# A change to a kernel

A Trainium2 kernel in raw Bass. Each change is traced through the code before it is run; then its result is given, and at the end why.

## The inputs

The reference program's inputs, by name, type and shape:

~~~text
x: float32 [1, 256, 1024]
ctx_4096: float32 [1, 4096, 1024]
L0_xattn_Wq: float32 [1024, 1024]
L0_xattn_bq: float32 [1024]
L0_xattn_Wk: float32 [1024, 1024]
L0_xattn_bk: float32 [1024]
L0_attn_Wq_down: float32 [1024, 128]
L0_attn_Wq_up: float32 [128, 1024]
L0_attn_Wq_rope: float32 [1024, 8192]
L0_attn_Wkv_down: float32 [1024, 128]
L0_attn_Wk_up: float32 [128, 1024]
L0_attn_Wv_up: float32 [128, 1024]
L0_attn_Wk_rope: float32 [1024, 64]
L0_attn_Wo: float32 [1024, 1024]
L0_ffn_W1: float32 [4096, 1024]
L0_ffn_b1: float32 [4096]
L0_ffn_W2: float32 [1024, 4096]
L0_ffn_b2: float32 [1024]
~~~

## The kernel

This version passes the check below. Parts that the changes do not touch are left out, as marked.

~~~python
import math
from contextlib import ExitStack
import concourse.bass as bass
from concourse import mybir
ALU = mybir.AluOpType
ACT = mybir.ActivationFunctionType
AX = mybir.AxisListType
F32 = mybir.dt.float32
F32R = mybir.dt.float32r
BF16 = mybir.dt.bfloat16
F16 = mybir.dt.float16
ds = bass.ds
P = 128
HALF = 512
CH = 4
# ... lines 16 to 20 left out
ROPE, HEAD, NHEADS, LATENT = 64, 8, 128, 128
GROUP = 4
SLOTS = 3
class Chain:
    def __init__(self, eng, sem, base=0):
        self.eng, self.sem, self.base, self.n = eng, sem, base, 0
# ... lines 27 to 32 left out
def product(pe, out, left, right, start, stop):
    (lh, ll), (rh, rl) = left, right
    pe.matmul(out, lh, rh, start=start, stop=False, skip_group_check=True)
    pe.matmul(out, lh, rl, start=False, stop=False, skip_group_check=True)
    return pe.matmul(out, ll, rh, start=False, stop=stop, skip_group_check=True)
def build(nc, x, ctx_in, Wq, bq, Wk, bk, Wqd, Wqu, Wqr, Wkvd, Wku, Wvu, Wkr, Wo, W1, b1, W2, b2, out):
    _, T, D = x.shape
    _, S, _ = ctx_in.shape
    F = W1.shape[0]
    QT, KT = T // P, D // P
    NCTX = S // HALF
    NF = F // P
    NG = NHEADS // GROUP
    GC = GROUP * ROPE
    assert T == 256 and D == 1024 and QT == 2 and KT == 8 and NCTX == 8 and NF == 32 and NG == 32
    assert Wqr.shape == (D, NHEADS * ROPE) and LATENT == P
    x_t = x.rearrange("a (t p) d -> p (a t) d", p=P)
    out_t = out.rearrange("a (t p) d -> p (a t) d", p=P)
    wq_t = Wq.rearrange("(p r) n -> p r n", r=KT)
    wk_t = Wk.rearrange("(p r) n -> p r n", r=KT)
    ctx_t = ctx_in.rearrange("a (c p t) d -> (a c) p t d", c=NCTX, t=CH)
    rope_t = Wqr.rearrange("(k p) n -> p k n", p=P)
# ... lines 55 to 62 stand in the diff
            return scope.enter_context(nc.sbuf_tensor(name, shape, dt))
        def sem(name):
            return top.enter_context(nc.semaphore(name))
        bank = [top.enter_context(nc.psum_tensor(f"bank{i}", [P, HALF], F32)) for i in range(8)]
        ring = [sb(top, f"ring{i}", [P, CH * D]) for i in range(2)]
# ... lines 68 to 74 stand in the diff
        mv = sb(top, "mv", [P, QT, 2])
        exp_table = sb(top, "exp_table", [P, 1])
        lnv = sb(top, "lnv", [P, 8, QT])
        act_all = sb(top, "act_all", [P, 4, KT, T], F32R)
        act_h = [act_all[:, i, :, :] for i in range(2)]
        act_l = [act_all[:, 2 + i, :, :] for i in range(2)]
        am1 = sb(top, "am1", [P, NF])
        am2 = sb(top, "am2", [P, KT * CH])
        ring_ready = [sem(f"ring_ready{i}") for i in range(2)]
        in_x = [sem(f"in_x{n}") for n in ("0a", "0b", "1")]
        in_bias, in_down, in_up = sem("in_bias"), sem("in_down"), sem("in_up")
# ... lines 86 to 88 left out
        COLS = [slice(h * HALF, (h + 1) * HALF) for h in range(2)]
        out_done = sem("out_done")
# ... lines 91 to 109 left out
        def layernorm_part(dve, n, t, j):
            link = Chain(dve, ln_chain, (n * QT + t) * LN_LINKS + j)
            link(dve.bn_stats(stats[:, t, j, :], xr[:, t, j * HALF:(j + 1) * HALF]))
        def layernorm_close(dve, n, t):
# ... lines 114 to 116 left out
            link(dve.tensor_scalar(lnv[:, 3, t:t + 1], mv[:, t, 1:2], EPS, -0.5, ALU.add, ALU.mult))
# ... lines 118 to 120 left out
        def layernorm_factor(dve, n, t):
# ... lines 122 to 127 left out
            link(dve.scalar_tensor_tensor(out=rstd, in0=w, scalar=1.5, in1=r, op0=ALU.add, op1=ALU.mult))
# ... lines 129 to 134 left out
        def y_row_act(act, n, t, h, ynat):
            act.wait_ge(ln_shift, n * QT + t + 1)
            act.activation(ynat[:, t, COLS[h]], xr[:, t, COLS[h]], ACT.Identity, scale=lnv[:, 6, t:t + 1],
                           bias=shift_row(t)).then_inc(y_act, 1)
        def y_row_dve(dve, n, t, h, ynat):
            dve.tensor_scalar(ynat[:, t, COLS[h]], xr[:, t, COLS[h]], mv[:, t, 0:1], lnv[:, 6, t:t + 1],
# ... lines 141 to 163 left out
        with xs:
            WT_h = [sb(xs, f"xa_WT_h{i}", [P, KT, HALF], F32R) for i in range(2)]
            WT_l = [sb(xs, f"xa_WT_l{i}", [P, KT, HALF], F32R) for i in range(2)]
            scores = sb(xs, "scores", [P, QT, S])
            ynat = scores[:, :, 0:D]
# ... lines 169 to 172 left out
            panel = [sb(xs, f"panel{i}", [P, D]) for i in range(2)]
# ... lines 174 to 186 left out
            IN_Q, IN_SCORES, IN_ATTEND = 8, 3, 2
            BEFORE_ATTEND = IN_Q + IN_SCORES * NCTX
# ... lines 189 to 194 left out
            def w1_rows(n):
                return w1_n[ds(n, 1)].rearrange("a p d -> p (a d)")
            def scores_panels(i, b):
                at = IN_SCORES * b
                return [(i * 6 + (IN_Q + at + p), (at + p) % 2, i * 3 + (IN_Q + at + p) // 2) for p in range(IN_SCORES)]
# ... lines 200 to 202 left out
            def query_sync(sp):
                for h in range(2):
                    sp.dma_start(xr[:, 0, COLS[h]], x_t[:, 0, COLS[h]]).then_inc(in_x[h], 16)
                sp.dma_start(xr[:, 1, :], x_t[:, 1, :]).then_inc(in_x[2], 16)
# ... lines 207 to 232 left out
            def main_q(pe, c, jj, between=None):
# ... lines 234 to 236 left out
                for k in range(KT):
                    pe.wait_ge(tb_lo, YT + KT * c + k + 1)
                    last = product(pe, bank[4 + v % 4][:, 0:T],
# ... lines 240 to 244 left out
            def query_tensor(pe):
# ... lines 246 to 255 left out
                    last.then_inc(tb_ready, 1)
                landed(pe, 0, USE_WQ)
                for k in range(KT):
# ... lines 259 to 265 stand in the diff
                    if k in (4, 5):
                        turn(1, k - 4)
                main_q(pe, 0, 0, first_turns)
# ... lines 269 to 276 left out
                def wk_products(i, c):
# ... lines 278 to 280 left out
                    for j in range(CH):
# ... lines 282 to 286 left out
                        last = product(pe, bank[4 + v % 4][:, 0:T],
# ... lines 288 to 295 left out
                for r in range(KT):
                    last = product(pe, bank[0][0:1, 0:T], (bk_h[:, r:r + 1], bk_l[:, r:r + 1]),
# ... lines 298 to 315 left out
                                turn_context(i - i0)
                            if (i, c) != (0, 0):
                                wk_products(i, c)
# ... lines 319 to 325 stand in the diff
                    y_row_act(act, 0, 0, h, ynat)
                layernorm_root(act, 0, 1)
                y_row_act(act, 0, 1, 1, ynat)
# ... lines 329 to 331 left out
                def high_q(r):
                    act.wait_ge(ob_ready, r + 1)
                    act.activation(act_h[1][:, r, :], bank[4 + r % 4][:, 0:T], ACT.Identity,
                                   bias=bqc[:, r:r + 1]).then_inc(ob_hi, 1)
# ... lines 336 to 338 left out
                    for j in range(CH):
                        act.activation(nat_h(c)[:, j, :], raw(c)[:, j, :], ACT.Copy).then_inc(wk_hi, 1)
                for kk in range(YT):
# ... lines 342 to 348 stand in the diff
                    if k % 2:
                        high_q(k // 2)
                high_wk(0)
# ... lines 352 to 361 left out
            def query_vector(dve):
# ... lines 363 to 380 left out
                def low_q(r):
                    dve.wait_ge(ob_hi, r + 1)
                    dve.scalar_tensor_tensor(out=act_l[1][:, r, :], in0=bank[4 + r % 4][:, 0:T],
                                             scalar=bqc[:, r:r + 1], in1=f32(act_h[1][:, r, :]),
                                             op0=ALU.add, op1=ALU.subtract).then_inc(ob_lo, 1)
# ... lines 386 to 396 left out
                dve.tensor_tensor(bk_l[:, :], bkc[:, :], f32(bk_h[:, :]), ALU.subtract).then_inc(bk_split, 1)
                dve.wait_ge(b1_ready, 1)
                dve.tensor_copy(b1c[:, :], bank[7][:, 0:NF]).then_inc(a_misc, 1)
# ... lines 400 to 433 left out
                    eng.wait_ge(n_hi, c1 * CH + (j + 1))
                    eng.tensor_tensor(nat_l(b)[:, j, :], raw(b)[:, j, :], f32(nat_h(b)[:, j, :]), ALU.subtract).then_inc(done, 1)
            sb_ready, sb_hi, sb_lo = sem("sb_ready"), sem("sb_hi"), sem("sb_lo")
# ... lines 437 to 446 stand in the diff
                with sp.Fori(0, NCTX // 2 - 1) as i:
                    for b in range(2):
                        load_panels(i, b, (0, 1))
                        sp.wait_ge(sb_ready, i * (2 * KT) + KT * (b + 1))
                        load(sp, b, raw(b), ctx_t[ds(i * 2 + (b + 2), 1)].rearrange("a p t d -> p (a t) d"))
# ... lines 452 to 458 left out
            def scores_tensor(pe, first_turn):
# ... lines 460 to 465 left out
                def step(c, b, n_next, ahead, first_turn=None):
                    if ahead:
                        landed(pe, 1 - b, n_next)
                    for k in range(KT):
                        if ahead:
# ... lines 471 to 476 left out
                        for kk in (2 * (k % 4), 2 * (k % 4) + 1):
# ... lines 478 to 480 left out
                            last = product(pe, sbank[:, :],
# ... lines 482 to 494 left out
            def scores_scalar(act, first_exps, first_turned):
# ... lines 496 to 499 left out
                def scores_out(c, b, t):
                    act.wait_ge(s_ready, c * 2 + (2 + t + 1))
                    act.activation(scores[:, t, ds(c * HALF, HALF)], bank[4 + 2 * b + t][:, :],
                                   ACT.Identity, bias=qbk[:, t:t + 1]).then_inc(s_out, 1)
# ... lines 504 to 526 left out
            def scores_vector(dve, first_low):
# ... lines 528 to 531 left out
                def panel_maximum(i, b, p):
                    c = i * 2 + b
                    out = (am2[:, ds(c * 2, 1)], am2[:, ds(c * 2 + 1, 1)], am1[:, ds(c + IN_Q, 1)])[p]
                    maximum_panel(dve, scores_panels(i, b)[p][1], scores_panels(i, b)[p][2], out)
                def scores_maximum(c, t):
                    dve.wait_ge(s_out, c * 2 + (SBANKS + t + 1))
                    dve.tensor_reduce(cmax[:, t, ds(c, 1)], scores[:, t, ds(c * HALF, HALF)],
# ... lines 539 to 548 left out
                def shift(t):
                    dve.wait_ge(s_max, 2 * (NCTX - 1) + t + 1)
                    link(dve.tensor_reduce(rmax[:, t:t + 1], cmax[:, t, :], axis=AX.X, op=ALU.max, negate=True))
                    dve.tensor_scalar_mul(nbias[:, t:t + 1], rmax[:, t:t + 1], float(D) ** -0.5).then_inc(nb_ready, 1)
                for k in range(4, KT):
                    low(0, k, k + 1)
                for q in range(6, IN_Q):
# ... lines 556 to 572 left out
            with at:
                prob = [sb(at, f"prob{i}", [P, QT, HALF]) for i in range(2)]
# ... lines 575 to 581 left out
                att_chain = sem("att_chain")
                ATT_LINKS = 6
                SECOND_TURN_AT = (2, 0)
# ... lines 585 to 592 stand in the diff
                    with sp.Fori(0, NCTX // 2 - 1) as i:
                        for b in range(2):
                            load_panels(i, b, (0, 1))
                            sp.wait_ge(n_dve, i * 4 + 2 * (b + 1))
                            sp.wait_ge(n_pool, i * 4 + 2 * (b + 1))
                            load(sp, b, raw(b), ctx_t[ds(i * 2 + (b + 2), 1)].rearrange("a p t d -> p (a t) d"))
# ... lines 599 to 606 left out
                def attend_tensor(pe):
# ... lines 608 to 622 left out
                    def values(b, t, q, h, start, stop):
                        return product(pe, bank[4 + 2 * q + h][:, :],
                                       (pt_h[b][:, t, q * P:(q + 1) * P], pt_l[b][:, t, q * P:(q + 1) * P]),
                                       (nat_h(b)[:, t, h * HALF:(h + 1) * HALF],
                                        nat_l(b)[:, t, h * HALF:(h + 1) * HALF]), start, stop)
# ... lines 628 to 644 left out
                    def step(c, b, ahead, end=False):
                        if ahead:
# ... lines 647 to 671 left out
                def attend_scalar(act):
                    def exp(c1, b, q):
                        act.activation(prob[b][:, q, :], scores[:, q, ds(c1 * HALF, HALF)], ACT.Exp,
                                       bias=nbias[:, q:q + 1], scale=float(D) ** -0.5,
                                       accum_out=sums[:, q, ds(c1, 1)]).then_inc(p_ready, 1)
# ... lines 677 to 718 left out
                def attend_vector(dve):
# ... lines 720 to 727 left out
                    def maxima(i, b):
                        c = i * 2 + b
                        outs = [am2[:, ds(c * 2 + (NCTX * 2 + j), 1)] for j in range(2)]
                        for (_, buf, uses), o in zip(attend_panels(i, b), outs):
                            maximum_panel(dve, buf, uses, o)
                    def first_low(q):
                        dve.wait_ge(pt_hi, q + 1)
                        own = slice(q * P, (q + 1) * P)
                        dve.tensor_tensor(pt_l[0][:, :, own], bank[q][:, :].rearrange("p (t k) -> p t k", t=CH),
                                          f32(pt_h[0][:, :, own]), ALU.subtract).then_inc(pt_lo, 1)
# ... lines 738 to 756 left out
                    link(dve.tensor_reduce(den[:, :], sums[:, :, :], axis=AX.X, op=ALU.add))
                    link(dve.reciprocal(rden[:, :], den[:, :]))
                    def add_attention(q, h):
                        dve.wait_ge(pv_done, NCTX + 1 + (1 + h if q else 0))
                        link(dve.scalar_tensor_tensor(
                            out=xr[:, q, h * HALF:(h + 1) * HALF], in0=bank[4 + 2 * q + h][:, :],
                            scalar=rden[:, q:q + 1], in1=xr[:, q, h * HALF:(h + 1) * HALF],
                            op0=ALU.mult, op1=ALU.add))
# ... lines 765 to 781 left out
        inl1, mag1 = sb(top, "inl1", [P, KT]), sb(top, "mag1", [P, KT])
        inl2, mag2, unmag2 = (sb(top, n, [P, NF]) for n in ("inl2", "mag2", "unmag2"))
        colmax1, colmax2 = sb(top, "colmax1", [P, KT]), sb(top, "colmax2", [P, NF])
        sw1, rw1 = sb(top, "sw1", [P, NF]), sb(top, "rw1", [P, NF])
        sw2, rw2, rowmax2 = (sb(top, n, [P, KT]) for n in ("sw2", "rw2", "rowmax2"))
        sx2 = sb(top, "sx2", [P, T])
        rows_q = sb(top, "rows_q", [P, 4, T])
        sx1, rsx = (rows_q[:, i, :] for i in range(2))
        stage = [sb(top, f"stage{i}", [P, T]) for i in range(2)]
        rowc = sb(top, "rowc", [P, 3, QT])
        onat = sb(top, "onat", [P, QT, D])
        oT = onat[:, :, :].rearrange("p t d -> p (t d)").rearrange("p (k q) -> p k q", k=KT)
        ml = ExitStack()
        with ml:
# ... lines 796 to 846 left out
            SHIFT = 10.0 * math.log(2.0)
            filled, cleared, perm = sem("filled"), sem("cleared"), sem("perm")
            with ExitStack() as pr:
# ... lines 850 to 855 left out
                def spread_keys(sp, b):
                    sp.dma_start(f32(kmix[0:ROPE, b * GROUP:(b + 1) * GROUP, :]),
                                 f32(krope[0:ROPE, 1, :]).unsqueeze(1).to_broadcast([ROPE, GROUP, T])).then_inc(k_spread, 16)
# ... lines 859 to 867 left out
                def content_gpsimd(pool):
# ... lines 869 to 873 left out
                    for b in range(QBUF):
                        pool.tensor_copy(kmix[96:100, b * GROUP:(b + 1) * GROUP, :],
                                         ident[96:100, 96:100].unsqueeze(2).to_broadcast([GROUP, GROUP, T])).then_inc(cleared, 1)
# ... lines 877 to 881 left out
                def content_tensor(pe):
# ... lines 883 to 908 left out
                    for kt in range(QT):
                        for h in range(2):
                            pe.matmul(bank[2 * kt + h][:, :], ckv[:, kt * P:(kt + 1) * P],
                                      up_v[:, h * HALF:(h + 1) * HALF], start=True, stop=True).then_inc(v_ready, 1)
# ... lines 913 to 989 left out
            RSQRT = float(HEAD + ROPE) ** -0.5
# ... lines 991 to 1011 left out
            def add_parts(eng, tile):
                o = oT[:, tile, :]
                outputs_landed(eng, tile)
                eng.tensor_tensor(o, part(tile, 0), part(tile, 1), ALU.add).then_inc(o_sum, 1)
                eng.wait_ge(o_sum, tile * 2 + 1)
                eng.tensor_tensor(o, o, part(tile, 2), ALU.add).then_inc(o_sum, 1)
# ... lines 1018 to 1038 left out
            def ot_low(dve, tiles):
                dve.wait_ge(ot_hi, ot_part_of(tiles[-1]) + 1)
                own = slice(tiles[0], tiles[-1] + 1)
# ... lines 1042 to 1059 left out
            with ExitStack() as hd:
# ... lines 1061 to 1077 left out
                def heads_sync(sp):
                    def content(g):
# ... lines 1080 to 1088 left out
                        own = slice(b * GROUP, (b + 1) * GROUP)
# ... lines 1090 to 1139 left out
                def heads_tensor(pe):
                    def rope_q(g, pair, k0):
# ... lines 1142 to 1146 left out
                        if k0 == 0 and g == 0:
                            pe.wait_ge(v_lo, pair + 1)
                        elif k0 == 0:
                            pe.wait_ge(q_cp, (g - 1) * 2 + pair + 1)
                            pe.wait_ge(q_lo, (g - 1) * GROUP + 2 * (pair + 1))
# ... lines 1152 to 1293 left out
                def heads_scalar(act):
# ... lines 1295 to 1298 left out
                    def high_q(g, pair):
                        if not valid(g):
                            return
                        act.wait_ge(q_ready, g * 2 + pair + 1)
# ... lines 1303 to 1305 left out
                        act.activation(qmix[b][0:ROPE, h + 1, :], bank[pair][ROPE:P, 0:T], ACT.Copy).then_inc(q_cp, 1)
                        act.activation(qrope[b][ROPE:P, h + 1, :], bank[pair][ROPE:P, 0:T], ACT.Copy).then_inc(q_hi, 1)
                    def max_rows(g):
# ... lines 1309 to 1311 left out
                        act.activation(qmix[g % QBUF][96:100, :, :],
                                       bank[2][0:GROUP, 0:T].unsqueeze(1).to_broadcast([GROUP, GROUP, T]), ACT.Copy,
                                       bias=SHIFT / RSQRT).then_inc(m_row, 1)
# ... lines 1315 to 1363 left out
                def heads_vector(dve, link):
# ... lines 1365 to 1369 left out
                    def low_q(g, pair):
                        if not valid(g):
                            return
                        dve.wait_ge(q_hi, g * GROUP + 2 * (pair + 1))
                        for s in range(2):
                            h = 2 * pair + s
                            own, other = slice(s * ROPE, (s + 1) * ROPE), slice((1 - s) * ROPE, (2 - s) * ROPE)
                            dve.tensor_tensor(qrope[g % QBUF][other, h, :], bank[pair][own, 0:T], f32(qrope[g % QBUF][own, h, :]),
# ... lines 1378 to 1387 left out
                    for g in range(FIRST, NG):
# ... lines 1389 to 1408 left out
                        if g % 2 == 1 and LATE + (g + 1) // 2 < NF:
# ... lines 1410 to 1413 left out
                    dve.wait_ge(w1_max, NF - LATE)
# ... lines 1415 to 1421 left out
                    for q in range(QT):
                        own = own_rows(q)
                        dve.reciprocal(rsum[:, own], part(LAST, 3)[:, own]).then_inc(o_rec, 1)
                        dve.wait_ge(o_sum, LAST * 2 + 2 * (q + 1))
                        dve.wait_ge(o_rec, LAST + 1 + q)
                        dve.tensor_tensor(oT[:, LAST, own], oT[:, LAST, own], rsum[:, own], ALU.mult).then_inc(o_norm, 1)
                        ot_low_last(dve, q)
                def heads_gpsimd(pool):
                    def values():
                        for kt in range(QT):
                            for h in range(2):
                                r = by_head(vrest[:, kt, h * HALF:(h + 1) * HALF])
# ... lines 1434 to 1455 left out
                    for q in range(QT):
                        own = own_rows(q)
                        o = oT[:, LAST, own]
                        pool.tensor_tensor(o, part(LAST, 0)[:, own], part(LAST, 1)[:, own], ALU.add).then_inc(o_sum, 1)
                        pool.wait_ge(o_sum, LAST * 2 + 2 * q + 1)
                        pool.tensor_tensor(o, o, part(LAST, 2)[:, own], ALU.add).then_inc(o_sum, 1)
        ff = ExitStack()
        with ff:
            hT = sb(ff, "hT", [P, NF, T])
            yT, ym = hT[:, 0:KT, :], hT[:, KT:2 * KT, :]
            runmax, absh = sb(ff, "runmax", [P, T]), sb(ff, "absh", [P, 2, CH, T])
            rnd = [sb(ff, f"rnd{i}", [P, HALF]) for i in range(4)]
            W_all = sb(ff, "W_all", [P, 4, KT, HALF], F32R)
# ... lines 1469 to 1483 left out
            hp_ready, h_scaled, hm, ab_ready, r_max = (sem(n) for n in ("hp_ready", "h_scaled", "hm", "ab_ready", "r_max"))
            NW1 = NF // CH
# ... lines 1486 to 1502 left out
            def spread_factors(pe, n):
                pe.wait_ge(row_factor, n + 1)
                for i, out in enumerate((bank[4][:, T:2 * T], bank[5][:, 0:T])[:n + 1]):
                    for t in range(QT):
                        last = pe.transpose(out[:, t * P:(t + 1) * P], rowc[:, 1 + i, t:t + 1].to_broadcast([P, P]), ident[:, :])
# ... lines 1508 to 1511 left out
            NQ = F // D
            q2_chain, q2_b, q2_hi, q2_lo = (sem(n) for n in ("q2_chain", "q2_b", "q2_hi", "q2_lo"))
# ... lines 1514 to 1520 stand in the diff
            EVEN_AT = ((), (), (), (), (), (0,), (), ())
            V_h, V_l = W_h[0], W_l[0]
# ... lines 1523 to 1538 stand in the diff
                def clear(a):
                    pe.matmul(bank[a][:, :], zero[:, 0:P], zero[:, :], start=True, stop=False, skip_group_check=True)
                def turn_tile(b, k):
                    for j in range(CH):
                        last = pe.transpose(bank[k % 4][:, j * P:(j + 1) * P], raw(b)[:, j, k * P:(k + 1) * P], ident[:, :])
                    last.then_inc(j_ready, 1)
# ... lines 1545 to 1550 stand in the diff
                            turn(1, 1, k)
                        elif k < KT - LAG:
                            if first is None:
                                turn(c, b, k + LAG)
                        elif ahead:
# ... lines 1556 to 1558 left out
                        if first == 0 and k == 0:
                            pe.wait_ge(b_lo, 4 + (NW1 + 1) * KT - 1)
                        elif first == 0 and k == KT - 1:
# ... lines 1562 to 1585 stand in the diff
                    last.then_inc(y_turned, 1)
                def warm(count):
                    for _ in range(count):
                        clear(7)
                pe.wait_ge(h_scaled, CH + NF - 1)
# ... lines 1591 to 1595 left out
                pe.wait_ge(h_scaled, CH + NF)
                warm(5)
                pe.wait_ge(r_max, NF + 1)
# ... lines 1599 to 1607 left out
                step(1, 1, 0, True, first=1)
                with pe.Fori(1, NQ - 1) as i:
                    for b in range(2):
# ... lines 1611 to 1616 stand in the diff
                    if j == 0:
                        landed(act, b, n)
                    act.activation(raw(b)[:, j, :], raw(b)[:, j, :], ACT.Copy,
                                   scale=rw2[:, CH * b + j:CH * b + j + 1]).then_inc(t2_ready, 1)
                def high(c1, k):
                    act.wait_ge(j_rnd, c1 * KT + (4 + k + 1))
                    act.wait_ge(j_done, c1 * KT + (k + 1))
                    act.activation(V_h[:, k, :], rnd[k % 4][:, :], ACT.Copy).then_inc(j_hi, 1)
                def shifted_h(nq, k, count=4):
                    n = nq * KT + k
                    tile = hT[:, ds(n, 1), :].rearrange("p a q -> p (a q)")
                    act.wait_ge(q2_chain, n + count)
                    act.activation(tile, tile, ACT.Identity, bias=mag2[:, ds(n, 1)]).then_inc(q2_b, 1)
                def high_h(nq, k):
                    n = nq * KT + k
                    act.wait_ge(q2_b, n + 1)
                    act.activation(hq_h[:, ds(n, 1), :].rearrange("p a q -> p (a q)"),
                                   hT[:, ds(n, 1), :].rearrange("p a q -> p (a q)"), ACT.Identity,
                                   bias=unmag2[:, ds(n, 1)]).then_inc(q2_hi, 1)
# ... lines 1636 to 1648 left out
                def step(c, b, n1, nq, more, first=None):
                    ahead = n1 is not None
                    for k in range(KT):
# ... lines 1652 to 1654 left out
                        if more and b == 1:
                            high_h(nq + 1, k)
# ... lines 1657 to 1663 left out
                        elif ahead:
                            high(c + 1, k + LAG - KT)
                        if more and b == 0:
                            shifted_h(nq + 1, k)
                            for j in () if first == 0 else EVEN_AT[k]:
                                scale_rows(c + 2, 0, n1 + 1, j)
                        if b == 1 and ahead and first is None and k < CH - 1:
                            scale_rows(c + 1, 0, n1, k + 1)
                step(0, 0, USE_W2, 0, True, first=0)
                step(1, 1, USE_W2 + 1, 0, True, first=1)
                with act.Fori(1, NQ - 1) as i:
                    for b in range(2):
# ... lines 1676 to 1684 stand in the diff
                    pool.wait_ge(j_hi, c1 * KT + (k + 1))
                    pool.tensor_tensor(V_l[:, k, :], rnd[k % 4][:, :], f32(V_h[:, k, :]), ALU.subtract).then_inc(j_lo, 1)
# ... lines 1687 to 1692 stand in the diff
                row_factors(dve, link, 1)
                def tile(x, n):
                    return x[:, ds(n, 1), :].rearrange("p a q -> p (a q)")
                def scaled(n, inverse):
                    dve.tensor_tensor(tile(hT, n), tile(hT, n), inverse, ALU.mult).then_inc(q2_chain, 1)
                def low_h(n):
                    dve.wait_ge(q2_hi, n + 1)
                    dve.scalar_tensor_tensor(out=tile(hq_l, n), in0=tile(hT, n), scalar=mag2[:, ds(n, 1)],
                                             in1=f32(tile(hq_h, n)), op0=ALU.subtract, op1=ALU.subtract).then_inc(q2_lo, 1)
                def rounded(c1, k, nq):
                    dve.wait_ge(j_ready, c1 * KT + (k + 1))
                    dve.wait_ge(j_lo, c1 * KT + (k + 1))
                    m = mag2[:, ds(nq * KT + k, 1)]
                    dve.tensor_scalar(rnd[k % 4][:, :], bank[k % 4][:, :], m, m, ALU.add, ALU.subtract).then_inc(j_rnd, 1)
# ... lines 1707 to 1716 left out
                def step(c, b, nq, ahead, more, first=None):
                    for k in range(KT):
                        if first == 0:
                            rounded(1, k, 0)
                        elif k < KT - LAG:
                            if first is None:
                                rounded(c, k + LAG, nq)
                        elif ahead:
                            rounded(c + 1, k + LAG - KT, nq + b)
                        if more and b == 0:
                            scaled(nq * KT + (KT + k), rsx[:, :])
                        elif more:
                            low_h(nq * KT + (KT + k))
                step(0, 0, 0, True, True, first=0)
                step(1, 1, 0, True, True, first=1)
                with dve.Fori(1, NQ - 1) as i:
                    for b in range(2):
                        step(i * 2 + b, b, i, True, True)
                step(NCH - 2, 0, NQ - 1, True, False)
                step(NCH - 1, 1, NQ - 1, False, False)
                dve.wait_ge(sx_copied, 2)
                def unscaled_outputs(tiles):
                    for r in tiles:
                        dve.scalar_tensor_tensor(out=yo[:, r, :], in0=bank[4 + r // 2][:, (r % 2) * T:(r % 2 + 1) * T],
                                                 scalar=sw2[:, r:r + 1], in1=sx2[:, :],
                                                 op0=ALU.mult, op1=ALU.mult).then_inc(y_chain, 1)
# ... lines 1743 to 1758 stand in the diff
                def _(sp):
                    query_sync(sp)
                    attend_sync(sp)
# ... lines 1762 to 1769 left out
                    sp.dma_start(raw(0)[:, :, 0:HALF], w1_t[2][:, :, 0:HALF]).then_inc(w1_left, 16)
                    sp.wait_ge(hb_ready, KT)
                    load(sp, 0, raw(0)[:, :, HALF:], w1_t[2][:, :, HALF:])
                    sp.wait_ge(hb_ready, 2 * KT)
                    load(sp, 1, raw(1), w1_t[3])
                    with sp.Fori(1, NW1 // 2 - 1) as i:
                        for b in range(2):
                            sp.wait_ge(hb_ready, i * (2 * KT) + KT * (b + 1))
                            load(sp, b, raw(b), w1_t[ds(i * 2 + (b + 2), 1)].rearrange("a p j n -> p (a j) n"))
                    for b in range(2):
                        sp.wait_ge(hb_ready, KT * (NW1 - 1 + b))
                        load(sp, b, raw(b), w2_t[:, CH * b:CH * b + CH, 0:D])
# ... lines 1782 to 1784 left out
                def _(pe):
# ... lines 1786 to 1842 left out
                    def first_step():
                        first_turn(4)
                        for k in range(KT):
                            pe.wait_ge(b_lo, 4 + k + 1)
                            pe.wait_ge(q1_lo, k + 1)
                            for j in range(CH):
                                last = product(pe, acc_first(j),
# ... lines 1850 to 1857 left out
                            for ahead in SECOND_TURNS[k]:
                                turn(1, 1, ahead)
# ... lines 1860 to 1864 left out
                    def step(c, b):
                        for slot in range(4 * CH):
# ... lines 1867 to 1873 left out
                            for kk in (2 * part, 2 * part + 1):
                                if j == 0:
                                    pe.wait_ge(b_lo, c * KT + (4 + kk + 1))
                                last = product(pe, acc(j),
# ... lines 1878 to 1893 left out
                def _(act):
# ... lines 1895 to 1901 left out
                    def biased(c, b, j):
                        act.wait_ge(h_scaled, c * CH + (CH + j + 1))
                        n = c * CH + j
                        tile = hT[:, ds(n, 1), :].rearrange("p a q -> p (a q)")
                        act.activation(absh[:, b, j, :], tile, ACT.Abs, bias=b1c[:, ds(n, 1)]).then_inc(ab_ready, 1)
                        act.activation(tile, tile, ACT.Identity, bias=b1c[:, ds(n, 1)])
                    def step(c, b, n2, inverse, first=False, tiles=TILES_AT, end=False):
                        act.wait_ge(hp_ready, c * CH + CH)
                        for k in range(KT):
# ... lines 1911 to 1918 left out
                            for j in tiles[k]:
                                if j == 0 and not first:
                                    act.wait_ge(r_max, c * CH - (CH - 1))
# ... lines 1922 to 1945 left out
                    for h in range(2):
                        act.activation(onat[:, 0, COLS[h]], onat[:, 0, COLS[h]], ACT.Copy,
# ... lines 1948 to 1951 left out
                    def scale_left(j):
                        if j == 0:
                            act.wait_ge(w1_left, 16)
                        own = raw(0)[:, j, 0:HALF]
                        act.activation(own, own, ACT.Copy, scale=rw1[:, 2 * CH + j:2 * CH + j + 1])
                    def scale_right(j):
                        if j == 0:
                            landed(act, 0, USE_W1 + 1)
                        own = raw(0)[:, j, HALF:]
                        act.activation(own, own, ACT.Copy, scale=rw1[:, 2 * CH + j:2 * CH + j + 1]).then_inc(t_ready, 1)
# ... lines 1962 to 1979 left out
                    w1_rows = lambda c2: lambda j: rw1[:, ds(c2 * CH + j, 1)]
# ... lines 1981 to 1990 left out
                def _(pool):
# ... lines 1992 to 2001 left out
                    pool.memset(runmax[:, :], 0.0).then_inc(r_max, 1)
# ... lines 2003 to 2012 left out
                def _(dve):
# ... lines 2014 to 2020 left out
                    def rounded(c1, k, mag):
# ... lines 2022 to 2024 left out
                        dve.tensor_scalar(rnd[k % 4][:, :], bank[k % 4][:, :], m, m, ALU.add, ALU.subtract).then_inc(b_ready, 1)
                    def first_rounded(k):
# ... lines 2027 to 2029 left out
                        dve.tensor_scalar(rnd[k % 4][:, :], bank[FIRST_BANK[k]][:, :], m, m, ALU.add, ALU.subtract).then_inc(b_ready, 1)
# ... lines 2031 to 2037 left out
                    def rows(c0, b, j):
                        n = c0 * CH + j
                        dve.wait_ge(r_max, n + 1)
                        dve.scalar_tensor_tensor(out=runmax[:, :], in0=absh[:, b, j, :], scalar=inl2[:, ds(n, 1)], in1=runmax[:, :],
                                                 op0=ALU.mult, op1=ALU.max).then_inc(r_max, 1)
                    def step(c, b, prev, mag, tiles=TILES_AT, first=False, end=False):
                        for k in range(KT):
# ... lines 2045 to 2052 left out
                            for j in tiles[k]:
# ... lines 2054 to 2061 left out
                                for own in MAXIMA_AT_LAST[j] if end else ():
                                    columns(c, b, own, 1, c * 3 + 3 * own)
                                    dve.wait_ge(hm, c * 3 + 3 * own + 2)
# ... lines 2065 to 2067 left out
                    def add_heads(q, h):
                        dve.wait_ge(x2_ready, 2 * q + h + 1)
                        c = slice(h * HALF, (h + 1) * HALF)
                        dve.tensor_tensor(xr[:, q, c], bank[2 * q + h][:, :], xr[:, q, c], ALU.add).then_inc(x2_done, 1)
# ... lines 2072 to 2091 left out
                    def columns_y(half):
# ... lines 2093 to 2096 left out
                        own = slice(4 * half, 4 * half + 4)
                        dve.tensor_scalar(inl1[:, own], colmax1[:, own], THRESHOLD, None, ALU.is_le).then_inc(y_inl, 2)
# ... lines 2099 to 2119 left out
                    def codes_y(p):
                        dve.wait_ge(ys_ready, p + 1)
                        for i in range(2):
                            k = 2 * p + i
                            turned = bank[2 + p][:, i * T:(i + 1) * T]
                            dve.tensor_scalar(turned if p else yT[:, k, :], turned, mag1[:, k:k + 1],
                                              mag1[:, k:k + 1], ALU.add, ALU.subtract).then_inc(q1_b, 1)
# ... lines 2127 to 2173 left out
~~~

## The check

Each version is built for the chip and then run in the instruction-level simulator with its race detector on. The run must end, and the outputs must be finite and agree with the reference within bounds. A version can fail by a data race, a semaphore race, a deadlock, NaN or inf, wrong values, a read of memory that it has not written, or a refusal by the build. The simulator fills memory that was never written with NaN and refuses most reads of bytes that still belong to an earlier tile.

## Change 1, to the kernel above

~~~diff
--- before.py
+++ after.py
@@ -55,8 +55,8 @@
     wo_t = Wo.rearrange("(k p) n -> p k n", p=P)
     w1_n = W1.rearrange("(n p) d -> n p d", p=P)
     w1_t = W1.rearrange("(c j p) n -> c p j n", j=CH, p=P)
-    w2_t = W2.rearrange("(p r) n -> p r n", r=KT)
-    w2_flat = W2.rearrange("(p r) n -> p (r n)", r=KT)
+    w2_t = W2.rearrange("(r p) n -> p r n", p=P)
+    w2_r = W2.rearrange("(r p) n -> r p n", p=P)
     top = ExitStack()
     with top:
         def sb(scope, name, shape, dt=F32):
@@ -68,7 +68,7 @@
         xr = sb(top, "xr", [P, QT, D])
         ident = sb(top, "ident", [P, P])
         zero = sb(top, "zero", [P, HALF], F32R)
-        bqc, bkc, b2c = (sb(top, n, [P, KT]) for n in ("bqc", "bkc", "b2c"))
+        bqc, bkc = (sb(top, n, [P, KT]) for n in ("bqc", "bkc"))
         b1rows = sb(top, "b1rows", [NF, P])
         b1c = sb(top, "b1c", [P, NF])
         stats = sb(top, "stats", [P, QT, 2, 6])
@@ -259,7 +259,7 @@
                     turn(0, k)
                 def first_turns(k):
                     if k == 4:
-                        pe.wait_ge(in_bias, 64)
+                        pe.wait_ge(in_bias, 48)
                         pe.wait_ge(tb_lo, 8)
                         pe.transpose(bank[7][:, 0:NF], b1rows[:, :], ident[0:NF, 0:NF]).then_inc(b1_ready, 1)
                         landed(pe, 1, USE_WQ)
@@ -319,7 +319,6 @@
             def query_scalar(act):
                 act.dma_start(bqc[:, :], bq.rearrange("(p r) -> p r", r=KT)).then_inc(in_bias, 16)
                 act.dma_start(bkc[:, :], bk.rearrange("(p r) -> p r", r=KT)).then_inc(in_bias, 16)
-                act.dma_start(b2c[:, :], b2.rearrange("(p r) -> p r", r=KT)).then_inc(in_bias, 16)
                 act.dma_start(b1rows[:, :], b1.rearrange("(t p) -> t p", p=P)).then_inc(in_bias, 16)
                 layernorm_root(act, 0, 0)
                 for h in range(2):
@@ -342,7 +341,7 @@
                     high(kk, act_h[0][:, 2 * kk:2 * kk + 2, :].rearrange("p k q -> p (k q)"))
                 for k in range(KT):
                     high(YT + k, WT_h[0][:, k, :])
-                act.wait_ge(in_bias, 64)
+                act.wait_ge(in_bias, 48)
                 act.activation(bk_h[:, :], bkc[:, :], ACT.Copy).then_inc(bk_split, 1)
                 for k in range(KT):
                     high(YT + KT + k, WT_h[1][:, k, :])
@@ -437,10 +436,12 @@
             s_ready, s_out, s_max = sem("s_ready"), sem("s_out"), sem("s_max")
             SBANKS = 4
             nb_chain, nb_ready = sem("nb_chain"), sem("nb_ready")
+            def w2_panel(r, c):
+                return w2_r[ds(r, 1), :, c * D:(c + 1) * D].rearrange("a p n -> p (a n)")
             def scores_sync(sp):
                 def load_panels(i, b, which):
                     c = i * 2 + b
-                    sources = (w2_flat[:, ds(c * (2 * D), D)], w2_flat[:, ds(c * (2 * D) + D, D)], w1_rows(c + IN_Q))
+                    sources = (w2_panel(i, 2 * b), w2_panel(i, 2 * b + 1), w1_rows(c + IN_Q))
                     for p in which:
                         q, buf, _ = scores_panels(i, b)[p]
                         load_panel(sp, q, buf, sources[p])
@@ -585,8 +586,7 @@
                 def attend_sync(sp):
                     scores_sync(sp)
                     def load_panels(i, b, which):
-                        c = i * 2 + b
-                        sources = [w2_flat[:, ds(c * (2 * D) + (NCTX * 2 + j) * D, D)] for j in range(2)]
+                        sources = [w2_panel(i + NCTX // 2, 2 * b + j) for j in range(2)]
                         for p in which:
                             q, buf, _ = attend_panels(i, b)[p]
                             load_panel(sp, q, buf, sources[p])
@@ -1514,7 +1514,7 @@
             unmag_ready = sem("unmag_ready")
             t2_ready, j_ready, j_rnd, j_hi, j_lo, j_done = (
                 sem(n) for n in ("t2_ready", "j_ready", "j_rnd", "j_hi", "j_lo", "j_done"))
-            y_chain, y_bias, y_turned, y_out, y_acc = (sem(n) for n in ("y_chain", "y_bias", "y_turned", "y_out", "y_acc"))
+            y_chain, y_turned, y_out, b2_added = (sem(n) for n in ("y_chain", "y_turned", "y_out", "b2_added"))
             LAG = 4
             THIRD_AT = ((0,), (), (1,), (), (2,), (), (3,), ())
             ODD_AT = ((0,), (1,), (2,), (3,), (), (), (), ())
@@ -1523,16 +1523,21 @@
             hq_h = act_all[:, :, :, :].rearrange("p i k q -> p (i k) q")
             hq_l = W_all[:, 2:4, :, :].rearrange("p i k n -> p (i k n)").rearrange("p (n q) -> p n q", q=T)
             yo = oT
+            b2_rows = absh[:, 0, :, :].rearrange("p j q -> p (j q)")
             NCH = 2 * NQ
             def ffn2_sync(sp):
                 with sp.Fori(0, NQ - 1) as i:
                     for b in range(2):
                         sp.wait_ge(j_ready, i * (2 * KT) + KT * (b + 1))
                         load(sp, b, raw(b), w2_t[:, CH * b:CH * b + CH, ds(i * D + D, D)])
+                sp.wait_ge(r_max, NF + 1)
+                sp.dma_start(b2_rows, b2.rearrange("(o d) -> o d", o=1).to_broadcast([P, D])).then_inc(in_bias, 16)
                 for t in range(QT):
-                    sp.wait_ge(y_out, QT + t + 1)
-                    sp.dma_start(out_t[:, t, :], xr[:, t, :]).then_inc(out_done, 16)
-                sp.wait_ge(out_done, QT * 16)
+                    sp.wait_ge(y_out, t + 1)
+                    sp.dma_start(out_t[:, t, 0:HALF], xr[:, t, 0:HALF]).then_inc(out_done, 16)
+                sp.wait_ge(y_out, QT + 1)
+                sp.dma_start(out_t[:, 0, HALF:D], xr[:, 0, HALF:D]).then_inc(out_done, 16)
+                sp.wait_ge(out_done, 2 * QT * 16)
             def ffn2_tensor(pe):
                 pe.sem_inc(j_done, KT)
                 pe.sem_inc(j_ready, KT)
@@ -1545,6 +1550,12 @@
                 def turn(c1, b, k):
                     pe.wait_ge(j_rnd, c1 * KT + (k + 1))
                     turn_tile(b, k)
+                def output_product(b, nq, k, j, stop):
+                    r, n = CH * b + j, nq * KT + k
+                    return product(pe, bank[4 + r // 2][:, (r % 2) * T:(r % 2 + 1) * T],
+                                   (V_h[:, k, j * P:(j + 1) * P], V_l[:, k, j * P:(j + 1) * P]),
+                                   (hq_h[:, ds(n, 1), :].rearrange("p a q -> p (a q)"),
+                                    hq_l[:, ds(n, 1), :].rearrange("p a q -> p (a q)")), False, stop)
                 def step(c, b, nq, ahead, first=None):
                     for k in range(KT):
                         if first == 0 and k >= KT - LAG:
@@ -1562,24 +1573,25 @@
                             pe.wait_ge(b_lo, 4 + (NW1 + 1) * KT)
                         pe.wait_ge(j_lo, c * KT + (4 + k + 1))
                         pe.wait_ge(q2_lo, nq * KT + (k + 1))
-                        n = nq * KT + k
+                        if not ahead and k >= KT - 2:
+                            continue
                         for j in range(CH):
                             if first == 0 and k == 0 and j == 2:
                                 pe.wait_ge(q2_chain, 5)
                                 clear(5)
-                            r = CH * b + j
-                            last = product(pe, bank[4 + r // 2][:, (r % 2) * T:(r % 2 + 1) * T],
-                                           (V_h[:, k, j * P:(j + 1) * P], V_l[:, k, j * P:(j + 1) * P]),
-                                           (hq_h[:, ds(n, 1), :].rearrange("p a q -> p (a q)"),
-                                            hq_l[:, ds(n, 1), :].rearrange("p a q -> p (a q)")), False, not ahead and k == KT - 1)
-                            if not ahead and k == KT - 1 and j == 1:
-                                last.then_inc(y_acc, 1)
+                            last = output_product(b, nq, k, j, False)
                         last.then_inc(j_done, 1)
                         if not ahead and k == KT - 3:
                             rows_back(0)
+                def last_products(b, nq):
+                    for j in range(CH):
+                        for k in (KT - 2, KT - 1):
+                            last = output_product(b, nq, k, j, k == KT - 1)
+                        if j % 2:
+                            last.then_inc(j_done, 1)
                 def rows_back(h):
                     for r in range(CH * h, CH * h + CH):
-                        pe.wait_ge(y_bias, r + 1)
+                        pe.wait_ge(y_chain, r + 1)
                         for t in range(QT):
                             last = pe.transpose(bank[2 * t + h][:, (r % CH) * P:(r % CH + 1) * P],
                                                 yo[:, r, t * P:(t + 1) * P], ident[:, :])
@@ -1611,6 +1623,7 @@
                         step(i * 2 + b, b, i, True)
                 step(NCH - 2, 0, NQ - 1, True)
                 step(NCH - 1, 1, NQ - 1, False)
+                last_products(1, NQ - 1)
                 rows_back(1)
             def ffn2_scalar(act):
                 def scale_rows(c1, b, n, j):
@@ -1676,9 +1689,8 @@
                         step(i * 2 + b, b, i + (USE_W2 + b), i, True)
                 step(NCH - 2, 0, USE_W2 + NQ - 1, None, False)
                 step(NCH - 1, 1, None, None, False)
-                for r in range(KT):
-                    act.wait_ge(y_chain, r + 1)
-                    act.activation(yo[:, r, :], yo[:, r, :], ACT.Identity, bias=b2c[:, r:r + 1]).then_inc(y_bias, 1)
+                act.wait_ge(y_out, QT + 2)
+                act.dma_start(out_t[:, 1, HALF:D], xr[:, 1, HALF:D]).then_inc(out_done, 16)
             def ffn2_gpsimd(pool):
                 pool.sem_inc(j_lo, 4 + KT)
                 def low(c1, k):
@@ -1687,6 +1699,11 @@
                 with pool.Fori(1, NCH) as c:
                     for k in range(KT):
                         low(c, k)
+                pool.wait_ge(in_bias, 64)
+                for h in range(2):
+                    for t in range(QT):
+                        own = xr[:, t, COLS[h]]
+                        pool.tensor_tensor(own, own, b2_rows[:, COLS[h]], ALU.add).then_inc(b2_added, 1)
             def ffn2_vector(dve):
                 dve.sem_inc(j_rnd, 4 + KT)
                 link = Chain(dve, q2_chain)
@@ -1743,16 +1760,15 @@
                 def add_rows(h):
                     dve.wait_ge(y_turned, h + 1)
                     for t in range(QT):
-                        v = xr[:, t, :].rearrange("q (p r) -> q p r", r=KT)[:, :, 4 * h:4 * h + 4]
-                        dve.tensor_tensor(v, bank[2 * t + h][:, :].rearrange("q (r p) -> q p r", p=P), v,
-                                          ALU.add).then_inc(y_out, 1)
+                        dve.wait_ge(b2_added, 2 * h + t + 1)
+                        v = xr[:, t, COLS[h]]
+                        dve.tensor_tensor(v, bank[2 * t + h][:, :], v, ALU.add).then_inc(y_out, 1)
                 dve.wait_ge(j_done, NCH * KT)
                 unscaled_outputs(range(CH))
                 add_rows(0)
-                dve.wait_ge(y_acc, 1)
-                unscaled_outputs((CH, CH + 1))
-                dve.wait_ge(j_done, (NCH + 1) * KT)
-                unscaled_outputs((CH + 2, CH + 3))
+                for pair in range(2):
+                    dve.wait_ge(j_done, (NCH + 1) * KT - 2 + pair + 1)
+                    unscaled_outputs((CH + 2 * pair, CH + 2 * pair + 1))
                 add_rows(1)
             with nc.Block() as block:
                 @block.sync
~~~

### Trace

1. The hunks, in order.
 - `w2_t` takes row order `(r p)`, and `w2_r` replaces `w2_flat`.
 - `b2c` is dropped.
 - The PE and Activation waits on `in_bias` go from 64 to 48, and the `b2c` load goes.
 - The score and attend panels come from `w2_panel`.
 - `y_bias` and `y_acc` go; `b2_added` appears.
 - `b2_rows` aliases `absh[:, 0]` and is loaded late by SP. The output leaves in four half-row DMAs.
 - `output_product` and `last_products` reorder the last two k of the final step. `rows_back` waits on `y_chain`.
 - Activation issues one output DMA. Pool adds `b2_rows` into `xr`. DVE adds contiguous halves and waits on `j_done` 71 and 72.

2. Do panels still match the columns of `am2`? W2 is [1024, 4096], four panels of 1024 per row group.
 - Scores: column `c * 2 + p` with c = 2i+b is 4i+2b+p. `w2_panel(i, 2 * b + p)` is group i, quarter 2b+p. For i=0, b=1, columns 2 and 3 hold group 0, quarters 2 and 3. For i=3, b=1, columns 14 and 15 hold group 3.
 - Attend: column 16+4i+2b+j, source group i+4, quarter 2b+j. The last is column 31, group 7, quarter 3.
 - The old flat offset m*1024 gave group m//4 too, so column m keeps group m//4 and any reduction by group stays aligned. The slice [1,128,1024] rearranges to [128,1024], the form of `w1_rows`.

3. Is the weight path consistent with the new row order? `raw(b)[:, j]` holds rows (4b+j)*128+p, and `scale_rows` uses `rw2` column 4b+j, the same group. `turn_tile` puts group j at columns j*128, and the product's lhsT slice `j*P:(j+1)*P` yields output partition p for feature (4b+j)*128+p. `rows_back` transposes tile r into `bank[2 * t + h]`, columns (r%4)*128. Bank column x is therefore feature h*512+x, which is `xr[:, t, COLS[h]]`. The strided view is rightly gone.

4. `in_bias`: three Activation DMAs remain (bq, bk, b1rows), 48 in all. Both printed early waits ask for 48. The fourth increment is issued by SP after `r_max` reaches NF+1 = 33, far behind the PE and Activation waits, so it cannot satisfy them early. Pool waits for 64, which needs all four. Any other wait on `in_bias` would stand in lines left out.

5. Can the `b2_rows` DMA overwrite live `absh`? Its shape is [P, 4*256] = [P, 1024] = D, so it fits.
 - Printed writer: `biased`. Printed reader: `rows`, where n waits for `r_max` n+1 and increments. The memset gives 1, and n=31 completes at 33.
 - SP waits for 33, so all 32 reads are done. Each read followed its write, which closes the overwrite question too.
 - The column statistics feed `inl2`, which `rows` reads, so by dependence they precede. Their lines are left out.
 - The DRAM source is [1, D] broadcast to [P, D]. The Trainium skill's DMA page says a source may repeat, while a destination should name each element once; it does here.

6. Pool addition: `tensor_tensor` on SBUF operands only, all F32 [128, 512], is legal. Pool never touches PSUM here. Is `xr` still being read or written elsewhere? The last printed writer before this phase is `add_heads`; the normalised rows made from `xr` feed all of FFN1. `in_bias` 64 lies after SP's `j_ready` waits and `r_max` 33, hence after those uses. The four adds touch disjoint slices and all only read `b2_rows`, so no Pool add reads another's output. Increments come as (h,t) = (0,0),(0,1),(1,0),(1,1), values 1 to 4. DVE waits for 2h+t+1, the same list.

7. `j_done` arithmetic, NQ=4, NCH=8. The initial increment gives 8, and steps 0 to 6 bring 64. DVE's first wait is NCH*KT = 64: banks 4 and 5 took their last product in step 6. Step 7 has b=1 and its products write banks 6 and 7 only, so DVE reads 4 and 5 without meeting a PE product.
 In step 7, k=0..5 give 70, and k=6,7 perform the `j_lo` and `q2_lo` waits and then `continue`. `last_products` runs j=0 (k=6,7), j=1 (k=6,7) and increments to 71, then j=2, j=3, to 72. DVE waits for 72-2+0+1 = 71 and then 72.

8. Could DVE read bank 6 while PE writes it? r=4,5 lie in bank 6, from j=0,1. PE matmuls complete in program order by the TensorE page of the Trainium skill, so 71 means every bank 6 product is finished. What follows goes to bank 7. DVE reads bank 7 only after 72. The Activation wait on `j_done` peaks at 7*8+8 = 64, so skipping two increments starves nothing, and no `high` overwrites V slots 6 and 7. Every product still has start false, so the accumulation bits are not cleared. Each of the 4*2 deferred products occurs once.

9. `rows_back`: `y_chain` rises once per output tile, DVE writing `yo[:, r, :]`. PE waits for r+1, which now covers the only writer. Halves h=0 use banks 0 and 2, h=1 banks 1 and 3. The banks' earlier `rounded` reads precede `y_chain` on DVE. For deadlock: PE at k=5 waits for `y_chain` 4, DVE supplies it after 64. DVE then waits for `y_turned` 1 and `b2_added`. Pool finishes `low` up to c=7, whose inputs PE, DVE and Activation issued in step 6 and step 7's start, then awaits SP's load. SP awaits at most `j_ready` 48 and `r_max`. No edge returns.

10. Output: `y_out` 1 and 2 cover columns 0:512 of rows t=0,1; value 3 covers t=0 upper, and 4 (Activation) t=1 upper. DVE increments in exactly that order. DMA reads are of halves that no later Pool or DVE op writes. Four DMAs give 64, SP's wait is 2*2*16 = 64, and no intermediate value is awaited.

11. Space: `b2c` shrinks the allocation and nothing new is allocated. Printed lines show no surviving use of `b2c`, `w2_flat`, `y_bias` or `y_acc`.

12. Weighing: no fault is found. The riskiest new access is the DMA into `absh` followed by Pool's in-place add to `xr`. It is closed by `sp.wait_ge(r_max, NF + 1)`, `pool.wait_ge(in_bias, 64)` and `dve.wait_ge(b2_added, 2 * h + t + 1)`. Residual risk sits in left-out users of `absh` or `in_bias`. The forecast is that the version passes.

Verdict before the run: it passes the check (chance of passing: 88 in 100).

### Result

The version passed the check. It also gave the right result on a Trainium2 chip.

## Why change 1 passed

A near version failed with a data race:

~~~text
PsumBankConflict: PSUM bank conflict (core 0): DVE READ(bank6) and the earlier PE WRITE(bank6) both use PSUM bank 6, partitions 0-31, and nothing orders them: the earlier instruction is PE instruction #6837 and engine DVE is only synchronized with PE instructions through #6831.
Prior Instruction I-8491 :  PE Matmult out=[dt.float32@bank6_set+256:[[512, 128], [1, 256]]] in=[dt.float32r@act_all_set+7936:[[8192, 128], [1, 256]], dt.float32r@W_all_set+7808:[[16384, 128], [1, 128]]] start_tensor_calc=False stop_tensor_calc=True tile_size=(128, 128) tile_position=(0, 0)  update:S[j_done]++1
[cut]
~~~

From that version to this one:

~~~diff
--- before.py
+++ after.py
@@ -1588,5 +1588,6 @@
                         for k in (KT - 2, KT - 1):
                             last = output_product(b, nq, k, j, k == KT - 1)
-                        last.then_inc(j_done, 1)
+                        if j % 2:
+                            last.then_inc(j_done, 1)
                 def rows_back(h):
                     for r in range(CH * h, CH * h + CH):
@@ -1766,7 +1767,7 @@
                 unscaled_outputs(range(CH))
                 add_rows(0)
-                for j in range(CH):
-                    dve.wait_ge(j_done, (NCH + 1) * KT - 2 + j + 1)
-                    unscaled_outputs((CH + j,))
+                for pair in range(2):
+                    dve.wait_ge(j_done, (NCH + 1) * KT - 2 + pair + 1)
+                    unscaled_outputs((CH + 2 * pair, CH + 2 * pair + 1))
                 add_rows(1)
             with nc.Block() as block:
~~~

The tightest place is the end of the last step, where DVE drains bank 6 while PE still has products to issue. Tiles r = 4 and 5 share bank 6 (`bank[4 + r // 2]`), and r = 6 and 7 share bank 7. With `if j % 2:` the first new increment (70 to 71) sits on the last product of j = 1. DVE's wait for 71 therefore covers every bank 6 write, and 72 covers bank 7. Per the PSUM skill page, two engines conflict on a shared bank and quadrant even at disjoint columns, while TensorE matmuls complete in program order.

The near version incremented after each j. Its 71 meant only r = 4 was finished, and DVE read bank 6 while PE accumulated r = 5. The message names that pair: the PE write at `bank6_set+256` is r = 5, carries `update:S[j_done]++1`, and is #6837. DVE was synchronised through #6831, six instructions earlier: two k times three matmuls in `product`. Pairing both the increments and the waits removes that overlap.

The late `b2_rows` load holds by `sp.wait_ge(r_max, NF + 1)`, `pool.wait_ge(in_bias, 64)` and `dve.wait_ge(b2_added, 2 * h + t + 1)`.

The trace in hindsight. Steps 7 and 8 decided it: 8 + 56 = 64, then 70, then 71 after j = 1 and 72 after j = 3, with step 8 asking exactly the bank 6 question on which the near version failed. Steps 4 and 5 rested partly on left-out lines: other users of `in_bias`, and the statistics reads of `absh`. Steps 2, 3 and 6 also leaned on unseen consumers of `am2`, the layout of `rw2`, and other uses of `xr`. The simulator pass settles those doubts for the simulator; the correct result on the chip was also reported. Step 12 ranked the `absh` load and Pool add as riskiest, while the near version's run shows a fault at the bank 6 handover, which step 8 had closed.

To carry over. When a change lets DVE drain accumulators while PE is still multiplying, map each tile to its PSUM bank and check that the awaited increment follows the last PE write to the whole bank, not just to the tile's columns.
